# A change to a kernel

A Trainium2 kernel in raw Bass. Each change is traced through the code before it is run; then its result is given, and at the end why.

## The reference

~~~python
import numpy as np
import jax
import jax.numpy as jnp
def _softmax(x, axis=-1):
    return jax.nn.softmax(x, axis=axis)
def _gelu(x):
    return jax.nn.gelu(x, approximate=True)
def _silu(x):
    return jax.nn.silu(x)
def _sigmoid(x):
    return jax.nn.sigmoid(x)
def _layernorm(x, axis=-1, eps=1e-05):
    m = jnp.mean(x, axis=axis, keepdims=True)
    v = jnp.var(x, axis=axis, keepdims=True)
    return (x - m) / jnp.sqrt(v + eps)
def _scatter_add(tgt, idx, src, axis=0):
    return tgt.at[idx].add(src)
def _segment_sum(src, seg, n):
    return jax.ops.segment_sum(src, seg, n)
kernel_name = 'mk_decoder_preln_d1_seqx_r4_526f86'
def setup_inputs(seed: int=0):
    np.random.seed(seed)
    _w = jnp.asarray
    def _rec_inputs():
        import jax
        import jax.numpy as jnp
        _rk = jax.random.key(seed)
        x = 7.22e-05 + 1 * jax.random.normal(jax.random.fold_in(_rk, 1), (4, 512, 512), jnp.float32)
        _lenS = 512 - jax.random.randint(jax.random.fold_in(_rk, 7), (4,), 0, max(1, 512 // 4) + 1, jnp.int32)
        _lenS2 = 512 - jax.random.randint(jax.random.fold_in(_rk, 8), (4,), 0, max(1, 512 // 4) + 1, jnp.int32)
        _ctx_2048P = jax.random.normal(jax.random.fold_in(_rk, 11), (4, 16, 512), jnp.float32)
        _ctx_2048c = jax.random.dirichlet(jax.random.fold_in(_rk, 511), 0.3 * jnp.ones((16,), jnp.float32), (4, 512))
        _ctx_2048t = jnp.einsum('bsk,bkd->bsd', _ctx_2048c, _ctx_2048P)
        _ctx_2048t = _ctx_2048t * jax.lax.rsqrt(jnp.mean(jnp.square(_ctx_2048t)) + 1e-12) * 0.953939
        ctx_2048 = 4.13588e-05 + 0.999923 * (_ctx_2048t + 0.3 * jax.random.normal(jax.random.fold_in(_rk, 611), (4, 512, 512), jnp.float32))
        return (x, ctx_2048)
    x, ctx_2048 = _rec_inputs()
    def _L0_attn_setup():
        import jax, jax.numpy as jnp
        import numpy as np
        B, S, D = (2, 512, 512)
        H, G = (32, 8)
        GS = H // G
        HD = D // H
        key = jax.random.key(seed)
        ks = jax.random.split(key, 5)
        x = jax.random.normal(ks[0], (B, S, D), dtype=jnp.float32)
        Wq = jax.random.normal(ks[1], (D, D), dtype=jnp.float32) * 0.02
        Wk = jax.random.normal(ks[2], (G * HD, D), dtype=jnp.float32) * 0.02
        Wv = jax.random.normal(ks[3], (G * HD, D), dtype=jnp.float32) * 0.02
        Wo = jax.random.normal(ks[4], (D, D), dtype=jnp.float32) * 0.02
        return {'x': x, 'Wq': Wq, 'Wk': Wk, 'Wv': Wv, 'Wo': Wo}
    _L0_attn_all = _L0_attn_setup()
    _L0_attn_in = {k: v for k, v in _L0_attn_all.items() if k in ('Wq', 'Wk', 'Wv', 'Wo')}
    del _L0_attn_all
    def _L0_xattn_setup():
        import jax, jax.numpy as jnp
        import numpy as np
        N_HEAD = 8
        key = jax.random.key(seed)
        k1, k2, k3 = jax.random.split(key, 3)
        b, d, m = (4, 256, 512)
        c, n = (256, 512)
        q = jax.random.normal(k1, (b, d, m), dtype=jnp.float32)
        k = jax.random.normal(k2, (d // d * b, d, n), dtype=jnp.float32).reshape(b, d, n)
        v = jax.random.normal(k3, (b, c, n), dtype=jnp.float32)
        return {'q': q, 'k': k, 'v': v}
    _L0_xattn_all = _L0_xattn_setup()
    _L0_xattn_in = {k: v for k, v in _L0_xattn_all.items() if k in ()}
    del _L0_xattn_all
    def _L0_ffn_setup():
        import jax, jax.numpy as jnp
        import numpy as np
        EPS = 1e-05
        def _quant_weight(w):
            scale = jnp.mean(jnp.abs(w)) + EPS
            wq = jnp.clip(jnp.round(w / scale), -1.0, 1.0)
            return (wq, scale)
        def _quant_act(x):
            s = jnp.max(jnp.abs(x), axis=-1, keepdims=True) / 127.0 + EPS
            xq = jnp.clip(jnp.round(x / s), -128.0, 127.0)
            return (xq, s)
        def _qlinear(x, w):
            wq, ws = _quant_weight(w)
            xq, xs = _quant_act(x)
            y = jnp.einsum('bsi,oi->bso', xq, wq)
            return y * xs * ws
        key = jax.random.key(seed)
        k1, k2, k3, k4 = jax.random.split(key, 4)
        H, I = (512, 2048)
        x = jax.random.normal(k1, (4, 1024, H), dtype=jnp.float32)
        w_gate = jax.random.normal(k2, (I, H), dtype=jnp.float32) * (1.0 / np.sqrt(H))
        w_up = jax.random.normal(k3, (I, H), dtype=jnp.float32) * (1.0 / np.sqrt(H))
        w_down = jax.random.normal(k4, (H, I), dtype=jnp.float32) * (1.0 / np.sqrt(I))
        return {'x': x, 'w_gate': w_gate, 'w_up': w_up, 'w_down': w_down}
    _L0_ffn_all = _L0_ffn_setup()
    _L0_ffn_in = {k: v for k, v in _L0_ffn_all.items() if k in ('w_gate', 'w_up', 'w_down')}
    del _L0_ffn_all
    return {'x': x, 'ctx_2048': ctx_2048, 'L0_attn_Wq': _L0_attn_in['Wq'], 'L0_attn_Wk': _L0_attn_in['Wk'], 'L0_attn_Wv': _L0_attn_in['Wv'], 'L0_attn_Wo': _L0_attn_in['Wo'], 'L0_ffn_w_gate': _L0_ffn_in['w_gate'], 'L0_ffn_w_up': _L0_ffn_in['w_up'], 'L0_ffn_w_down': _L0_ffn_in['w_down']}
def reference(x, ctx_2048, L0_attn_Wq, L0_attn_Wk, L0_attn_Wv, L0_attn_Wo, L0_ffn_w_gate, L0_ffn_w_up, L0_ffn_w_down):
    import jax
    import jax.numpy as jnp
    def _L0_attn_ref(x, Wq, Wk, Wv, Wo):
        import jax, jax.numpy as jnp
        import numpy as np
        B, S, D = (2, 512, 512)
        H, G = (32, 8)
        GS = H // G
        HD = D // H
        b, s, _ = x.shape
        q = (x @ Wq.T).reshape(b, s, G, GS, HD)
        k = (x @ Wk.T).reshape(b, s, G, HD)
        v = (x @ Wv.T).reshape(b, s, G, HD)
        scores = jnp.einsum('bqgjd,bkgd->bgjqk', q, k) / np.sqrt(HD).astype(np.float32)
        qpos = jnp.arange(s)
        mask = qpos[:, None] < qpos[None, :]
        scores = jnp.where(mask, -jnp.inf, scores)
        w = jax.nn.softmax(scores, axis=-1)
        ctx = jnp.einsum('bgjqk,bkgd->bqgjd', w, v).reshape(b, s, D)
        return ctx @ Wo.T
    def _L0_xattn_ref(q, k, v):
        import jax, jax.numpy as jnp
        import numpy as np
        N_HEAD = 8
        b, d, m = q.shape
        c = v.shape[1]
        h = N_HEAD
        qh = q.reshape(b * h, d // h, m)
        kh = k.reshape(b * h, d // h, -1)
        vh = v.reshape(b * h, c // h, -1)
        scale = 1.0 / jnp.sqrt(jnp.asarray(d // h, dtype=q.dtype))
        qk = jnp.einsum('bdm,bdn->bmn', qh, kh) * scale
        sm = jax.nn.softmax(qk, axis=-1)
        ret = jnp.einsum('bmn,bcn->bcm', sm, vh)
        return ret.reshape(b, c, m)
    def _L0_ffn_ref(x, w_gate, w_up, w_down):
        import jax, jax.numpy as jnp
        import numpy as np
        EPS = 1e-05
        def _quant_weight(w):
            scale = jnp.mean(jnp.abs(w)) + EPS
            wq = jnp.clip(jnp.round(w / scale), -1.0, 1.0)
            return (wq, scale)
        def _quant_act(x):
            s = jnp.max(jnp.abs(x), axis=-1, keepdims=True) / 127.0 + EPS
            xq = jnp.clip(jnp.round(x / s), -128.0, 127.0)
            return (xq, s)
        def _qlinear(x, w):
            wq, ws = _quant_weight(w)
            xq, xs = _quant_act(x)
            y = jnp.einsum('bsi,oi->bso', xq, wq)
            return y * xs * ws
        gate = jax.nn.silu(_qlinear(x, w_gate))
        up = _qlinear(x, w_up)
        return _qlinear(gate * up, w_down)
    x = x + _L0_attn_ref(_layernorm(x, axis=-1), L0_attn_Wq, L0_attn_Wk, L0_attn_Wv, L0_attn_Wo)
    x = x + _L0_xattn_ref(_layernorm(x, axis=-1), ctx_2048, ctx_2048)
    x = x + _L0_ffn_ref(_layernorm(x, axis=-1), L0_ffn_w_gate, L0_ffn_w_up, L0_ffn_w_down)
    return x
_drawn_inputs = setup_inputs
def setup_inputs(seed=0):
    import zlib
    import numpy as np
    out = dict(_drawn_inputs(seed))
    spreads = {}
    factors = {'L0_attn_Wq': 8.0, 'L0_attn_Wk': 7.743}
    for name, (base, spread) in spreads.items():
        noise = np.random.default_rng([zlib.crc32(name.encode()), seed]).standard_normal(out[name].shape)
        drawn = base * np.exp(spread * noise) if base else spread * noise
        out[name] = jnp.asarray(drawn.astype(out[name].dtype))
    for name, factor in factors.items():
        out[name] = (out[name] * factor).astype(out[name].dtype)
    return out
~~~

## The kernel

This version passes the check below. Parts that the changes do not touch are left out, as marked.

~~~python
import numpy as np
import concourse.bass as bass
from concourse import mybir
from contextlib import ExitStack
F32 = mybir.dt.float32
F32R = mybir.dt.float32r
BF16 = mybir.dt.bfloat16
ALU = mybir.AluOpType
ACT = mybir.ActivationFunctionType
AX = mybir.AxisListType
P = 128
BATCH, SEQ, DIM = 4, 512, 512
TOKENS = BATCH * SEQ
TILES = TOKENS // P
TPB = SEQ // P
KD = DIM // P
HEADS, GROUPS, HDIM = 32, 8, 16
GSZ = HEADS // GROUPS
XHEADS, XROWS = 8, 64
FF = 2048
KF = FF // P
LN_EPS = 1e-5
Q_EPS = 1e-5
MAGIC = 12582912.0
NEG = -1e30
LOWEST = -3e38
STACK = 96
UNROLL = 4
XSLOTS = 6
def rounds(eng, n, body, peel=1, drain=1):
    for q in range(n + drain):
        for u in range(UNROLL):
            body(q, u)
def lagged(q, u, lag):
    r, s = (u - lag) // UNROLL, (u - lag) % UNROLL
    return q + r, s, UNROLL * (q + r) + s
def live(i, n):
    return not isinstance(i, int) or 0 <= i < n
def due(value):
    return not isinstance(value, int) or value > 0
class Store:
    def __init__(self, nc, ctx, phase, sems_ctx):
        self.nc, self.ctx, self.phase, self.sems_ctx = nc, ctx, phase, sems_ctx
    def sb(self, name, shape, dt=F32):
        return self.ctx.enter_context(self.nc.sbuf_tensor(f"{self.phase}_{name}", shape, dt))
    def ps(self, name, shape, dt=F32):
        return self.ctx.enter_context(self.nc.psum_tensor(f"{self.phase}_{name}", shape, dt))
    def sem(self, name):
        return self.sems_ctx.enter_context(self.nc.semaphore(f"{self.phase}_{name}"))
    def sems(self, name, n=UNROLL):
        return [self.sem(f"{name}{k}") for k in range(n)]
def project_qkv(nc, io, scr, keep):
    with ExitStack() as ctx:
        m = Store(nc, ctx, "a", keep["semaphores"])
        NQ = DIM // P
        NT = NQ + 1
        W = DIM + 2 * P
# ... lines 58 to 63 left out
        parts = m.sb("parts", [P, NT, 3, SEQ], BF16)
        rest = m.sb("rest", [P, 2, SEQ])
        wst = m.sb("wst", [P, 3, FF]); absjunk = m.sb("absjunk", [P, 2, FF], BF16)
# ... lines 67 to 70 left out
        pv = m.ps("pv", [P, TPB, P])
        wraw_in, wof_in = m.sem("wraw_in"), m.sem("wof_in")
        consts, ident_z = m.sem("consts"), m.sem("ident_z")
        ones_set = m.sem("ones_set")
# ... lines 75 to 81 left out
        wst_in = m.sems("wst_in", 3)
        abs_done, total, scaled = m.sem("abs_done"), m.sem("total"), m.sem("scaled")
        block = ctx.enter_context(nc.Block())
# ... lines 85 to 98 left out
            def body(b, more):
                for t in range(NT):
                    sp.wait_ge(part_l, NT * b + t + 1)
                    sp.wait_ge(part_m, NT * b + t + 1)
                    sp.wait_ge(part_h, NT * b + t + 1)
                    if t < NQ:
                        dst = scr["qp"][:, bass.ds(DIM * b + P * t, P), :]
                    else:
                        dst = scr["kp"][:, bass.ds(P * b, P), :]
                    sp.dma_start(dst.rearrange("s r c -> r s c"), parts[:, t, :, :]).then_inc(parts_out[t], 16)
                    if more and t in (1, 2, 3):
                        load_ffn(b + 1, t - 1)
# ... lines 111 to 121 left out
        def _(pool):
# ... lines 123 to 143 left out
            def body(b):
# ... lines 145 to 217 left out
        def _(dve):
# ... lines 219 to 227 left out
                    dve.sem_inc(keep["dve_passed"], 1)
# ... lines 229 to 272 left out
            nc.vector.reduce_sum(tsum[:], pv[:, 0, 0:3 * BATCH].rearrange("p (w b) -> p w b", w=3), AX.X).then_inc(scaled, 1)
            dve.wait_ge(scaled, 1)
            nc.vector.tensor_scalar(keep["wscale"][:], tsum[:], 1.0 / (FF * DIM), Q_EPS, ALU.mult, ALU.add).then_inc(scaled, 1)
            dve.wait_ge(scaled, 2)
            nc.vector.reciprocal(keep["winv"][:], keep["wscale"][:])
        @block.tensor
        def _(pe):
            pe.wait_ge(consts, 1)
            pe.wait_ge(ones_set, 1)
            def turn(b, k):
                if due(KD * b + k - 1):
                    pe.wait_ge(lo_done, KD * b + k - 1)
                for t in range(TPB):
                    last = nc.tensor.transpose(tr[k % 2][:, t * P:(t + 1) * P], xn[:, t, k * P:(k + 1) * P],
                                               keep["ident"][:])
                last.then_inc(transposed, 1)
            def turn_v(b):
                pe.wait_ge(v_read, b + 1)
                for t in range(TPB):
                    last = nc.tensor.transpose(pv[:, t, :], vts[:, t * P:(t + 1) * P], keep["ident"][:])
                last.then_inc(v_turned, 1)
            def tile(b, t):
# ... lines 295 to 297 left out
                elif b > 0:
                    pe.wait_ge(rest_done, NT * (b - 1) + t + 1)
                bank = pj[t][:] if t < NT else pv[:].rearrange("p t c -> p (t c)")
                n = 0
                for k in range(KD):
                    for wp, xp in ((whi, xhi), (whi, xlo), (wlo, xhi)):
                        last = nc.tensor.matmul(bank, wp[:, k, t * P:(t + 1) * P], xp[:, b % 2, k, :], start=n == 0,
                                                stop=n == 3 * KD - 1)
                        n += 1
                last.then_inc(projected if t < NT else v_projected, 1)
            pe.wait_ge(normed, TPB)
            for k in range(KD):
                turn(0, k)
            pe.wait_ge(w_split, 1)
            for b in range(BATCH):
                more = b + 1 < BATCH
                pe.wait_ge(lo_done, KD * (b + 1))
                tile(b, 0)
                if b > 0:
                    turn_v(b - 1)
                tile(b, 1)
                tile(b, 2)
                if more:
                    pe.wait_ge(normed, TPB * (b + 2))
                    turn(b + 1, 0)
                    turn(b + 1, 1)
                tile(b, 3)
                if more:
                    turn(b + 1, 2)
                    turn(b + 1, 3)
                tile(b, 4)
                tile(b, 5)
            turn_v(BATCH - 1)
            pe.wait_ge(abs_done, 3 * BATCH)
            pe.wait_ge(v_kept, BATCH)
            nc.tensor.matmul(pv[:, 0, 0:3 * BATCH], ones[:], asum[:].rearrange("p w b -> p (w b)"), start=True,
# ... lines 334 to 340 stand in the diff
        ks = m.sb("ks", [P, UNROLL, SEQ], BF16)
        width = [SEQ - kb * P for kb in range(TPB)]
# ... lines 343 to 594 stand in the diff
                     io["ctx"][bass.ds(XROWS * head, XROWS), :]).then_inc(keep["k_in"][slot], 16)
def load_query_rows(sp, scr, keep, slot, head):
    for half in range(2):
        sp.dma_start(keep["qh"][half * XROWS:(half + 1) * XROWS, slot, :].bitcast(F32),
                     scr["xh"][bass.ds(XROWS * head, XROWS), :]).then_inc(keep["q_in"][slot], 16)
    sp.dma_start(keep["ql"][0:XROWS, slot, :].bitcast(F32), scr["xl"][bass.ds(XROWS * head, XROWS), :]).then_inc(keep["q_in"][slot], 16)
def output_projection(nc, io, scr, keep):
    with ExitStack() as ctx:
        m = Store(nc, ctx, "c", keep["semaphores"])
        o = m.sb("o", [P, UNROLL, DIM]); x = m.sb("x", [P, UNROLL, DIM])
        hi = m.sb("hi", [P, 2, KD, P], F32R); lo = m.sb("lo", [P, 2, KD, P], F32R)
        x1 = m.sb("x1", [P, UNROLL, DIM]); xn = m.sb("xn", [P, 2, DIM])
        xh = m.sb("xh", [P, UNROLL, DIM], F32R); xl = m.sb("xl", [P, UNROLL, DIM], F32R)
        stats = m.sb("stats", [P, 2, 6]); mv = m.sb("mv", [P, 2, 2]); rstd = m.sb("rstd", [P, 2])
        veps = m.sb("veps", [P, 2]); veps_done = m.sem("veps_done")
        tr = [m.ps(f"tr{k}", [P, KD, P]) for k in range(2)]; pj = [m.ps(f"pj{k}", [P, DIM]) for k in range(2)]
        ox_in, stored = m.sems("ox_in"), m.sems("stored")
        turned, hi_done, lo_done, projected = (m.sem(s) for s in ("turned", "hi_done", "lo_done", "projected"))
        x1_done, stat_done, aggr_done, rstd_done, normed = (m.sem(s) for s in ("x1_done", "stat", "aggr", "rstd", "normed"))
        xh_done, xl_done = m.sem("xh_done"), m.sem("xl_done")
        block = ctx.enter_context(nc.Block())
        @block.sync
        def _(sp):
            def body(q, u):
                i = UNROLL * q + u
                if live(i, TILES):
                    if due(i - UNROLL + 1):
                        sp.wait_ge(turned, i - UNROLL + 1)
                    sp.dma_start(o[:, u, :], scr["o"][bass.ds(P * i, P), :]).then_inc(ox_in[u], 16)
                    if due(i - UNROLL + 1):
                        sp.wait_ge(x1_done, i - UNROLL + 1)
                    sp.dma_start(x[:, u, :], io["x"][bass.ds(P * i, P), :]).then_inc(ox_in[u], 16)
            rounds(sp, TILES // UNROLL, body, drain=0)
            for i in range(2):
                load_context_rows(sp, io, keep, i, i)
            for s in range(UNROLL * XROWS // P):
                sp.wait_ge(stored[s], 48)
            for i in range(UNROLL):
                load_query_rows(sp, scr, keep, i, i)
        @block.gpsimd
        def _(pool):
            def body(q, u):
                _, s, j = lagged(q, u, 1)
                if live(j, TILES):
                    s = s % 2
                    pool.wait_ge(aggr_done, j + 1)
                    pool.sem_inc(keep["pool_passed"], 1)
                    nc.gpsimd.tensor_scalar(veps[:, s:s + 1], mv[:, s, 1:2], LN_EPS, None, ALU.add).then_inc(veps_done, 1)
                    pool.wait_ge(veps_done, j + 1)
                    nc.gpsimd.tensor_tensor(rstd[:, s:s + 1], veps[:, s:s + 1], keep["minus_half"][:, 0:1],
                                            ALU.pow).then_inc(rstd_done, 1)
            rounds(pool, TILES // UNROLL, body)
        @block.scalar
        def _(act):
            def body(q, u):
                i = UNROLL * q + u
                if live(i, TILES):
                    act.wait_ge(turned, i + 1)
# ... lines 653 to 670 left out
        def _(dve):
            def body(q, u):
# ... lines 673 to 687 left out
                    dve.sem_inc(keep["dve_passed"], 1)
# ... lines 689 to 701 left out
        def _(pe):
            def body(q, u):
                i = UNROLL * q + u
                if live(i, TILES):
# ... lines 706 to 708 left out
                    for k in range(KD):
                        last = nc.tensor.transpose(tr[u % 2][:, k, :], o[:, u, k * P:(k + 1) * P], keep["ident"][:])
                    last.then_inc(turned, 1)
                r, s, j = lagged(q, u, 1)
                if live(j, TILES):
# ... lines 714 to 717 left out
                    for k in range(KD):
                        for xp, wp in ((hi, "wo_hi"), (hi, "wo_lo"), (lo, "wo_hi")):
                            last = nc.tensor.matmul(pj[s % 2][:], xp[:, s % 2, k, :], keep[wp][:, k, :], start=n == 0,
# ... lines 721 to 724 left out
def cross_attention(nc, io, scr, keep):
    STEPS = BATCH * XHEADS
    PAIRS = STEPS // 2
    H = XROWS
    SCALE = float(XROWS) ** -0.5
    BANKS = 3
    with ExitStack() as ctx:
# ... lines 732 to 738 left out
        mx = m.sb("mx", [P, 2, KD]); mrow = m.sb("mrow", [KD, UNROLL, P], F32R)
        rden = m.sb("rden", [P, 2, DIM]); y = m.sb("y", [P, 2, DIM]); x1 = m.sb("x1", [P, 2, DIM]); x2 = m.sb("x2", [P, 2, DIM])
        p1 = [m.ps(f"p1{k}", [P, DIM]) for k in range(BANKS)]
        p2 = [m.ps(f"p2{k}", [P, DIM]) for k in range(BANKS)]
        pn = m.ps("pn", [P, DIM]); pd = m.ps("pd", [P, DIM])
        k_in, q_in, vt_in, m_in = keep["k_in"], keep["q_in"], m.sems("vt_in", 2), m.sems("m_in")
# ... lines 745 to 747 left out
        p1_full, p1_used = m.sem("p1_full"), m.sem("p1_used")
        scores, exps, halved, totalled, summed, weighted = (m.sem(s) for s in ("scores", "exps", "halved", "totalled", "summed", "weighted"))
        rden_done, y_done, x2_done = m.sem("rden_done"), m.sem("y_done"), m.sem("x2_done")
        block = ctx.enter_context(nc.Block())
# ... lines 752 to 758 left out
        TURNED = 1
        def p1_before(i, k):
            if isinstance(i, int):
                return max(5 * i + k - 1, 0) if i < STEPS else 5 * STEPS - 1
            return 5 * i + k - 1
        def p1_bank(u, k):
            return p1[(5 * u + k) % BANKS]
        def p1_through_turned(i):
            return 5 * STEPS if isinstance(i, int) and i == STEPS - 1 else p1_before(i + 1, TURNED) + 1
        def use_of(block_index):
            return block_index if block_index == 0 else block_index + 1
        @block.sync
        def _(sp):
            def body(q, u):
# ... lines 773 to 866 left out
                def maximum(n):
                    if live(i1, STEPS):
                        dve.wait_ge(p1_full, p1_before(i1, use_of(n)) + 1)
                        nc.vector.reduce_max(mx[:, s1 % 2, n:n + 1], p1_bank(u, use_of(n))[:], AX.X).then_inc(p1_used, 1)
# ... lines 871 to 916 left out
                def first_scores(n):
                    if not live(i1, STEPS):
                        return
                    if n == 0:
                        pe.wait_ge(q_in[s1], 48 * (r1 + 1))
                        pe.wait_ge(kl_done, i1 + 1)
                    k = use_of(n)
                    near = 5 * u + k < 2 or isinstance(i1, int) and i1 == 0
                    before = p1_before(i1, k) - (1 if near else 2)
                    if due(before):
                        pe.wait_ge(p1_used, before)
                    nc.tensor.matmul(p1_bank(u, k)[:], qh[:, s1, n * P:(n + 1) * P], kk[:, s1, :], start=True,
                                     stop=True).then_inc(p1_full, 1)
# ... lines 930 to 944 left out
                def turn_maxima():
                    if live(i2, STEPS):
                        pe.wait_ge(p1_used, 5 * i2 + 4)
                        nc.tensor.transpose(p1_bank(u, TURNED)[0:KD, 0:P], mx[:, s2 % 2, :], keep["ident"][:]).then_inc(p1_full, 1)
# ... lines 949 to 959 left out
                def weigh(nb):
                    if not live(pr, PAIRS):
                        return
                    if nb == 0:
                        if due(pr):
                            pe.wait_ge(y_done, pr)
                        pe.wait_ge(vt_in[slots[0] // 2], 32 * (q if u == 2 else q - 1))
                    for a in slots:
                        last = nc.tensor.matmul(pn[a % 2 * H:(a % 2 + 1) * H, :], vt[:, a, nb, :], probs[:, a, nb, :],
                                                start=nb == 0, stop=nb == KD - 1, skip_group_check=True)
                    if nb == KD - 1:
                        last.then_inc(weighted, 1)
# ... lines 972 to 983 left out
    BANKS = 3
# ... lines 985 to 1002 left out
        S = {n: m.sem(n + "_ok") for n in names}
        block = ctx.enter_context(nc.Block())
        LAST = TILES + 4
# ... lines 1006 to 1147 left out
                    dve.sem_inc(keep["dve_passed"], 1)
# ... lines 1149 to 1195 left out
                        last = nc.tensor.matmul(pd[j % 2][:], ht[:, j % 2, k, :], keep["wd"][:, k, :], start=k == 0, stop=k == KF - 1)
                    last.then_inc(S["down"], 1)
def decoder(nc, io, out):
    scr = {
        "qp": nc.dram_tensor("q_parts", (3, TOKENS, SEQ), BF16).ap(),
        "kp": nc.dram_tensor("k_parts", (3, BATCH * P, SEQ), BF16).ap(),
        "o": nc.dram_tensor("attn_out", (TOKENS, DIM), F32).ap(),
# ... lines 1203 to 1208 left out
        def sb(name, shape, dt=F32):
            return ctx.enter_context(nc.sbuf_tensor(name, shape, dt))
        def sems(name, n):
            return [ctx.enter_context(nc.semaphore(f"{name}{k}")) for k in range(n)]
        keep = {
            "semaphores": ctx,
            "dve_passed": ctx.enter_context(nc.semaphore("dve_passed")), "pool_passed": ctx.enter_context(nc.semaphore("pool_passed")),
            "ident": sb("ident", [P, P]), "identb": sb("identb", [P, P], BF16), "ones64": sb("ones64", [P, XROWS]),
            "mask_qk": sb("mask_qk", [P, SEQ], BF16), "mask_kq": sb("mask_kq", [P, GSZ, P], BF16),
            "wscale": sb("wscale", [P, 3]), "winv": sb("winv", [P, 3]), "minus_half": sb("minus_half", [P, TPB]), "wo_hi": sb("wo_hi", [P, KD, DIM], F32R), "wo_lo": sb("wo_lo", [P, KD, DIM], F32R),
# ... lines 1219 to 1221 left out
        keep.update(wg=sb("wg", [P, KD, FF], BF16), wu=sb("wu", [P, KD, FF], BF16), wd=sb("wd", [P, KF, DIM], BF16))
        self_attention(nc, io, scr, keep)
        keep.update(k2=sb("k2", [P, 2, DIM]), qh=sb("qh", [P, UNROLL, DIM], F32R), ql=sb("ql", [P, UNROLL, DIM], F32R),
                    k_in=sems("k_in", 2), q_in=sems("q_in", UNROLL))
        output_projection(nc, io, scr, keep)
        keep.update(ffn_x=sb("ffn_x", [P, XSLOTS, DIM]), ffn_x_in=sems("ffn_x_in", UNROLL))
# ... lines 1228 to 1248 left out
    io = {k: nc.dram_tensor(f"in_{k}", a.shape, mybir.dt.from_np(a.dtype), kind="ExternalInput").ap() for k, a in arrays.items()}
# ... lines 1250 to 1253 left out
~~~

## The check

Each version is built for the chip and then run in the instruction-level simulator with its race detector on. The run must end, and the outputs must be finite and agree with the reference within bounds. A version can fail by a data race, a semaphore race, a deadlock, NaN or inf, wrong values, a read of memory that it has not written, or a refusal by the build. The simulator fills memory that was never written with NaN and refuses most reads of bytes that still belong to an earlier tile.

## Change 1, to the kernel above

~~~diff
--- before.py
+++ after.py
@@ -334,7 +334,7 @@
                              stop=True).then_inc(total, 1)
 def self_attention(nc, io, scr, keep):
     STEPS = BATCH * GROUPS
-    BANKS = 3
+    BANKS1, BANKS2 = 4, 3
     with ExitStack() as ctx:
         m = Store(nc, ctx, "b", keep["semaphores"])
         qs = m.sb("qs", [P, UNROLL, GSZ, SEQ], BF16)
@@ -343,252 +343,234 @@
         at = [GSZ * sum(width[:kb]) for kb in range(TPB)]
         probs = m.sb("probs", [P, 2, GSZ * sum(width)])
         mx = m.sb("mx", [P, 2, GSZ * TPB]); mrow = m.sb("mrow", [GSZ * TPB, UNROLL, 2, P], BF16)
-        junk = m.sb("junk", [P, UNROLL, SEQ], BF16)
-        vs = m.sb("vs", [P, 2, TPB, 2 * HDIM])
+        junk = m.sb("junk", [P, 2 * UNROLL, SEQ], BF16)
         osb = m.sb("osb", [P, 2, SEQ]); rec = m.sb("rec", [P, 2, TPB, GSZ]); o = m.sb("o", [P, UNROLL, TPB, GSZ * HDIM])
-        CH = 2048
+        CH, PART = 2048, 512
         wst = m.sb("wst", [P, 2, CH])
-        p1 = [m.ps(f"p1{k}", [P, SEQ]) for k in range(BANKS)]
-        p2 = [m.ps(f"p2{k}", [P, SEQ]) for k in range(BANKS)]
-        pv = m.ps("pv", [P, SEQ]); pt = m.ps("pt", [P, TPB, GSZ, 2 * HDIM])
+        p1 = [m.ps(f"p1{k}", [P, SEQ]) for k in range(BANKS1)]
+        p2 = [m.ps(f"p2{k}", [P, SEQ]) for k in range(BANKS2)]
+        pv = m.ps("pv", [P, SEQ])
         stacks_in, m_in, o_out = m.sems("stacks_in"), m.sems("m_in"), m.sems("o_out")
         ones_set = m.sem("ones_set")
         p1_full, p1_used = m.sem("p1_full"), m.sem("p1_used")
         m_high = m.sem("m_high")
         scores, exps = m.sem("scores"), m.sem("exps")
-        v_slot, weighted, osb_full = m.sem("v_slot"), m.sem("weighted"), m.sem("osb_full")
-        o_turned, rec_done, o_ready = m.sem("o_turned"), m.sem("rec_done"), m.sem("o_ready")
-        wst_in, wq1, wq2, wq3 = m.sems("wst_in", 2), m.sem("wq1"), m.sem("wq2"), m.sem("wq3")
+        weighted, osb_full = m.sem("weighted"), m.sem("osb_full")
+        rec_done = m.sem("rec_done")
+        wst_in, wq1, wq2 = m.sems("wst_in", 2), m.sem("wq1"), m.sem("wq2")
         block = ctx.enter_context(nc.Block())
+        LAST = STEPS + 5
         BLOCKS = GSZ * TPB
-        USES, TURNED = BLOCKS + 1, 3
-        def use_of(block):
-            return block if block < TURNED else block + 1
-        def p1_bank(u, k):
-            return p1[(USES * u + k) % BANKS]
-        def p1_before(i, k):
-            if isinstance(i, int):
-                if i == 0:
-                    return k if k < TURNED else k - 1
-                if i == STEPS:
-                    return USES * STEPS - 1
-            return USES * i + k - 1
-        def p1_released(i, u, k):
-            near = USES * u + k < 2 or isinstance(i, int) and i == 0
-            return p1_before(i, k) - (1 if near else 2)
         STACK_LOADS = 6
         HEADROWS = GSZ * HDIM
-        EXPS = [(kb, j, SEQ // width[kb]) for kb in range(TPB) for j in range(0, GSZ, SEQ // width[kb])]
+        UNITS = []
+        for j in range(0, GSZ, 2):
+            UNITS += [((j, 0, 0), (j, 2, P)), ((j, 3, 0),), ((j, 1, 0), (j + 1, 1, 2 * P)), ((j + 1, 0, 0), (j + 1, 2, P)), ((j + 1, 3, 0),)]
+        NU = len(UNITS)
+        OUT, TURN = "out", "turn"
+        ORDER = [0, 1, OUT, 2, TURN] + list(range(3, NU))
+        USE = {}
+        for i in range(LAST):
+            for k in ORDER:
+                if 0 <= i - (4 if k == OUT else 1 if k == TURN else 0) < STEPS:
+                    USE[i, k] = len(USE)
+        def p1_bank(i, k):
+            return p1[USE[i, k] % BANKS1]
+        EXPS = []
+        for kb in range(TPB):
+            EXPS.append((kb, 0, GSZ, 0, P))
+            rest = width[kb] - P
+            if rest:
+                EXPS += [(kb, j, SEQ // rest, P, rest) for j in range(0, GSZ, SEQ // rest)]
         EXPS_OF = [sum(e[0] <= kb for e in EXPS) for kb in range(TPB)]
+        NE = len(EXPS)
         def pblock(s, kb):
             return probs[:, s, at[kb]:at[kb] + GSZ * width[kb]].rearrange("p (j w) -> p j w", j=GSZ)
         @block.sync
         def _(sp):
-            def body(q, u):
-                i = UNROLL * q + u
-                if live(i, STEPS):
-                    if due(len(EXPS) * (i - UNROLL + 1)):
-                        sp.wait_ge(scores, len(EXPS) * (i - UNROLL + 1))
+            for i in range(LAST):
+                s, g = i % BATCH, i // BATCH
+                if i < STEPS:
+                    if due(NE * (i - UNROLL + 1)):
+                        sp.wait_ge(scores, NE * (i - UNROLL + 1))
                     first = 0
                     for qpart, count in ((0, 3), (1, 2), (2, 1)):
                         rows = slice(first * HDIM, (first + count) * HDIM)
-                        src = scr["qp"][qpart, bass.ds(DIM * u + HEADROWS * q, HEADROWS), :].rearrange("(r j) c -> r (j c)", r=HDIM)
-                        sp.dma_start(qs[rows, u, :, :].rearrange("p j c -> p (j c)"),
-                                     src.unsqueeze(1).broadcast_to([HDIM, count, GSZ * SEQ])).then_inc(stacks_in[u], 16)
-                        sp.dma_start(ks[rows, u, :], scr["kp"][0:count, bass.ds(P * u + HDIM * q, HDIM), :]
-                                     .rearrange("s r c -> r s c")).then_inc(stacks_in[u], 16)
+                        src = scr["qp"][qpart, bass.ds(DIM * s + HEADROWS * g, HEADROWS), :].rearrange("(r j) c -> r (j c)", r=HDIM)
+                        sp.dma_start(qs[rows, s, :, :].rearrange("p j c -> p (j c)"),
+                                     src.unsqueeze(1).broadcast_to([HDIM, count, GSZ * SEQ])).then_inc(stacks_in[s], 16)
+                        sp.dma_start(ks[rows, s, :], scr["kp"][0:count, bass.ds(P * s + HDIM * g, HDIM), :]
+                                     .rearrange("s r c -> r s c")).then_inc(stacks_in[s], 16)
                         first += count
-                r, s, j = lagged(q, u, 2)
-                if live(j, STEPS):
-                    sp.wait_ge(p1_used, p1_before(j + 1, TURNED) + 1)
+                j = i - 2
+                if 0 <= j < STEPS:
+                    sp.wait_ge(p1_used, USE[j + 1, TURN] + 1)
                     for part in range(2):
-                        sp.dma_start(qs[STACK + part:STACK + part + 1, s, :, :].rearrange("p j c -> p (j c)"),
-                                     mrow[:, s, part, :]).then_inc(m_in[s], 16)
-            rounds(sp, STEPS // UNROLL, body)
+                        sp.dma_start(qs[STACK + part:STACK + part + 1, j % UNROLL, :, :].rearrange("p j c -> p (j c)"),
+                                     mrow[:, j % UNROLL, part, :]).then_inc(m_in[j % UNROLL], 16)
         @block.gpsimd
         def _(pool):
-            n = 0
-            for w, (name, dst) in enumerate((("w_gate", keep["wg"]), ("w_up", keep["wu"]), ("w_down", keep["wd"]))):
-                flat = dst[:].rearrange("p k n -> p (k n)")
-                inv = keep["winv"][:, w:w + 1]
-                chunks = KD * FF // CH
-                def quantise(c, s, count):
-                    out = flat[:, bass.ds(CH * c, CH)]
-                    nc.gpsimd.tensor_scalar(wst[:, s, :], wst[:, s, :], inv, MAGIC, ALU.mult, ALU.add).then_inc(wq1, 1)
-                    pool.wait_ge(wq1, count + 1)
-                    nc.gpsimd.tensor_scalar(out, wst[:, s, :], MAGIC, None, ALU.subtract).then_inc(wq2, 1)
-                    pool.wait_ge(wq2, count + 1)
-                    nc.gpsimd.tensor_scalar(out, out, 1.0, -1.0, ALU.min, ALU.max).then_inc(wq3, 1)
-                def load(c, s, count):
-                    if due(count - 1):
-                        pool.wait_ge(wq2, count - 1)
-                    pool.dma_start(wst[:, s, :], io[name][:, bass.ds(CH * c, CH)]).then_inc(wst_in[s], 16)
-                base = w * chunks
-                if w == 0:
-                    pool.wait_ge(stacks_in[0], 16 * STACK_LOADS)
-                load(0, 0, base)
-                for c in range(chunks):
-                    if c + 1 < chunks:
-                        load(c + 1, (c + 1) % 2, base + c + 1)
-                    pool.wait_ge(wst_in[c % 2], 16 * ((base + c) // 2 + 1))
-                    quantise(c, c % 2, base + c)
+            weights = (("w_gate", keep["wg"]), ("w_up", keep["wu"]), ("w_down", keep["wd"]))
+            LOADS = KD * FF // CH
+            PARTS = CH // PART
+            def load(c):
+                w, name = c // LOADS, weights[c // LOADS][0]
+                if due(PARTS * (c - 1)):
+                    pool.wait_ge(wq2, PARTS * (c - 1))
+                pool.dma_start(wst[:, c % 2, :], io[name][:, bass.ds(CH * (c % LOADS), CH)]).then_inc(wst_in[c % 2], 16)
+            def quantise(t):
+                c, part = divmod(t, PARTS)
+                if part == 0:
+                    if c + 1 < 3 * LOADS:
+                        load(c + 1)
+                    pool.wait_ge(wst_in[c % 2], 16 * (c // 2 + 1))
+                w = c // LOADS
+                raw = wst[:, c % 2, PART * part:PART * (part + 1)]
+                start = CH * (c % LOADS) + PART * part
+                out = weights[w][1][:].rearrange("p k n -> p (k n)")[:, start:start + PART]
+                nc.gpsimd.tensor_scalar(raw, raw, keep["winv"][:, w:w + 1], MAGIC, ALU.mult, ALU.add).then_inc(wq1, 1)
+                pool.wait_ge(wq1, t + 1)
+                nc.gpsimd.tensor_scalar(out, raw, MAGIC, None, ALU.subtract).then_inc(wq2, 1)
+                pool.wait_ge(wq2, t + 1)
+                nc.gpsimd.tensor_scalar(out, out, 1.0, -1.0, ALU.min, ALU.max)
+            pool.wait_ge(stacks_in[0], 16 * STACK_LOADS)
+            load(0)
+            for t in range(3 * LOADS * PARTS):
+                quantise(t)
         @block.scalar
         def _(act):
-            def body(q, u):
-                _, s2, i2 = lagged(q, u, 2)
-                _, s3, i3 = lagged(q, u, 3)
+            for i in range(LAST):
+                j, j3, j4 = i - 2, i - 3, i - 4
                 def exponential(n):
-                    if not live(i2, STEPS):
+                    if not 0 <= j < STEPS:
                         return
-                    kb, j0, nj = EXPS[n]
-                    w = width[kb]
-                    if n == 0 and due(i2 - 1):
-                        act.wait_ge(weighted, i2 - 1)
-                    act.wait_ge(scores, len(EXPS) * i2 + n + 1)
-                    nc.scalar.activation(pblock(s2 % 2, kb)[:, j0:j0 + nj, :],
-                                         p2[(len(EXPS) * s2 + n) % BANKS][:, 0:nj * w].rearrange("p (j c) -> p j c", j=nj),
+                    kb, j0, nj, c, w = EXPS[n]
+                    if n == 0 and due(j - 1):
+                        act.wait_ge(weighted, j - 1)
+                    act.wait_ge(scores, NE * j + n + 1)
+                    nc.scalar.activation(pblock(j % 2, kb)[:, j0:j0 + nj, c:c + w],
+                                         p2[(NE * j + n) % BANKS2][:, 0:nj * w].rearrange("p (j c) -> p j c", j=nj),
                                          ACT.Exp, scale=float(HDIM) ** -0.5).then_inc(exps, 1)
-                for n in range(8):
+                for n in range(5):
                     exponential(n)
-                if live(i3, STEPS):
-                    act.wait_ge(weighted, i3 + 1)
-                    if due(i3 - 1):
-                        act.wait_ge(o_turned, i3 - 1)
-                    nc.scalar.activation(osb[:, s3 % 2, :], pv[:], ACT.Copy).then_inc(osb_full, 1)
-                for n in range(8, len(EXPS)):
+                if 0 <= j3 < STEPS:
+                    act.wait_ge(weighted, j3 + 1)
+                    if due(j3 - 1):
+                        act.wait_ge(p1_full, USE[j3 + 2, OUT] + 1)
+                    nc.scalar.activation(osb[:, j3 % 2, :], pv[:], ACT.Copy).then_inc(osb_full, 1)
+                for n in range(5, NE):
                     exponential(n)
-                r, s, i = lagged(q, u, 4)
-                if live(i, STEPS):
-                    act.wait_ge(o_ready, i + 1)
-                    act.dma_start(scr["o"][SEQ * s:SEQ * (s + 1), bass.ds(HEADROWS * r, HEADROWS)].rearrange("(t p) c -> p t c", p=P),
+                if 0 <= j4 < STEPS:
+                    s, g = j4 % BATCH, j4 // BATCH
+                    act.wait_ge(p1_used, USE[i, OUT] + 1)
+                    act.dma_start(scr["o"][SEQ * s:SEQ * (s + 1), bass.ds(HEADROWS * g, HEADROWS)].rearrange("(t p) c -> p t c", p=P),
                                   o[:, s, :, :]).then_inc(o_out[s], 16)
-            rounds(act, STEPS // UNROLL, body, peel=2)
             for s in range(UNROLL):
                 act.wait_ge(o_out[s], 16 * (STEPS // UNROLL))
         @block.vector
         def _(dve):
             nc.vector.memset(ks[STACK:P, :, :], 1.0).then_inc(ones_set, 1)
-            def body(q, u):
-                i = UNROLL * q + u
-                r1, s1, i1 = lagged(q, u, 1)
-                r2, s2, i2 = lagged(q, u, 2)
-                r4, s4, i4 = lagged(q, u, 4)
-                def maximum(block):
-                    if not live(i, STEPS):
-                        return
-                    qt, k = block % TPB, use_of(block)
-                    w = (qt + 1) * P
-                    dve.wait_ge(p1_full, p1_before(i, k) + 1)
-                    dve.sem_inc(keep["dve_passed"], 1)
-                    nc.vector.tensor_tensor_reduce(out=junk[:, block % UNROLL, 0:w], in0=p1_bank(u, k)[:, 0:w],
-                                                   in1=keep["mask_qk"][:, SEQ - w:], scale=1.0, scalar=LOWEST,
-                                                   op0=ALU.add, op1=ALU.max, accum_out=mx[:, u % 2, block:block + 1]).then_inc(p1_used, 1)
-                for block in range(TURNED):
-                    maximum(block)
-                if live(i1, STEPS):
-                    bank = p1_bank(u, TURNED)[0:BLOCKS, 0:P]
-                    dve.wait_ge(p1_full, p1_before(i, TURNED) + 1)
-                    if due(32 * r1):
-                        dve.wait_ge(m_in[s1], 32 * r1)
-                    nc.vector.tensor_scalar(mrow[:, s1, 0, :], bank, -1.0, None, ALU.mult).then_inc(m_high, 1)
-                    dve.wait_ge(m_high, i1 + 1)
-                    nc.vector.scalar_tensor_tensor(out=mrow[:, s1, 1, :], in0=bank, scalar=-1.0, in1=mrow[:, s1, 0, :],
-                                                   op0=ALU.mult, op1=ALU.subtract).then_inc(p1_used, 1)
-                for block in range(TURNED, BLOCKS):
-                    maximum(block)
-                    if block == 8 and live(i4, STEPS):
-                        dve.wait_ge(o_turned, i4 + 1)
-                        nc.vector.reciprocal(rec[:, s4 % 2, :, :], pt[:, :, :, HDIM]).then_inc(rec_done, 1)
-                    if block == 10 and live(i4, STEPS):
-                        dve.wait_ge(rec_done, i4 + 1)
-                        if due(16 * r4):
-                            dve.wait_ge(o_out[s4], 16 * r4)
-                        nc.vector.tensor_tensor(o[:, s4, :, :].rearrange("p t (j d) -> p t j d", j=GSZ), pt[:, :, :, 0:HDIM],
-                                                rec[:, s4 % 2, :, :].unsqueeze(3).broadcast_to([P, TPB, GSZ, HDIM]),
-                                                ALU.mult).then_inc(o_ready, 1)
-                    if block == 13 and live(i2, STEPS):
-                        if due(i2 - 1):
-                            dve.wait_ge(weighted, i2 - 1)
-                        nc.vector.tensor_scalar(vs[:, s2 % 2, :, :], keep["v"][:, bass.ds(GROUPS * s2 + r2, 1), :, :].rearrange("p o t d -> p (o t) d"),
-                                                1.0, None, ALU.mult).then_inc(v_slot, 1)
-            rounds(dve, STEPS // UNROLL, body, peel=2)
+            for i in range(LAST):
+                for k in ORDER:
+                    if (i, k) not in USE:
+                        continue
+                    bank = p1_bank(i, k)
+                    dve.wait_ge(p1_full, USE[i, k] + 1)
+                    if k == OUT:
+                        j = i - 4
+                        turned = bank[:].rearrange("p (t j d) -> p t j d", t=TPB, j=GSZ)
+                        nc.vector.reciprocal(rec[:, j % 2, :, :], turned[:, :, :, HDIM]).then_inc(rec_done, 1)
+                        dve.wait_ge(rec_done, j + 1)
+                        if due(16 * (j // UNROLL)):
+                            dve.wait_ge(o_out[j % UNROLL], 16 * (j // UNROLL))
+                        nc.vector.tensor_tensor(o[:, j % UNROLL, :, :].rearrange("p t (j d) -> p t j d", j=GSZ), turned[:, :, :, 0:HDIM],
+                                                rec[:, j % 2, :, :].unsqueeze(3).broadcast_to([P, TPB, GSZ, HDIM]),
+                                                ALU.mult).then_inc(p1_used, 1)
+                    elif k == TURN:
+                        j = i - 1
+                        maxima = bank[0:BLOCKS, 0:P]
+                        if due(32 * (j // UNROLL)):
+                            dve.wait_ge(m_in[j % UNROLL], 32 * (j // UNROLL))
+                        nc.vector.tensor_scalar(mrow[:, j % UNROLL, 0, :], maxima, -1.0, None, ALU.mult).then_inc(m_high, 1)
+                        dve.wait_ge(m_high, j + 1)
+                        nc.vector.scalar_tensor_tensor(out=mrow[:, j % UNROLL, 1, :], in0=maxima, scalar=-1.0, in1=mrow[:, j % UNROLL, 0, :],
+                                                       op0=ALU.mult, op1=ALU.subtract).then_inc(p1_used, 1)
+                    else:
+                        for n, (j, qt, c) in enumerate(UNITS[k]):
+                            w, col = (qt + 1) * P, TPB * j + qt
+                            dve.sem_inc(keep["dve_passed"], 1)
+                            best = nc.vector.tensor_tensor_reduce(out=junk[:, 2 * ((NU * i + k) % BANKS1) + n, 0:w], in0=bank[:, c:c + w],
+                                                                  in1=keep["mask_qk"][:, SEQ - w:], scale=1.0, scalar=LOWEST,
+                                                                  op0=ALU.add, op1=ALU.max, accum_out=mx[:, i % 2, col:col + 1])
+                        best.then_inc(p1_used, 1)
         @block.tensor
         def _(pe):
-            def body(q, u):
-                i = UNROLL * q + u
-                _, s1, i1 = lagged(q, u, 1)
-                r2, s2, i2 = lagged(q, u, 2)
-                _, s3, i3 = lagged(q, u, 3)
-                _, s4, i4 = lagged(q, u, 4)
-                if isinstance(i, int) and i == 0:
-                    pe.wait_ge(ones_set, 1)
-                def first_scores(block):
-                    if not live(i, STEPS):
+            pe.wait_ge(ones_set, 1)
+            for i in range(LAST):
+                j2, j3, j4 = i - 2, i - 3, i - 4
+                def bank_free(k):
+                    if due(USE[i, k] - BANKS1 + 1):
+                        pe.wait_ge(p1_used, USE[i, k] - BANKS1 + 1)
+                def first_scores(k):
+                    if not i < STEPS:
                         return
-                    j, qt = divmod(block, TPB)
-                    w, k = (qt + 1) * P, use_of(block)
-                    if block == 0:
-                        pe.wait_ge(stacks_in[u], 16 * STACK_LOADS * (q + 1))
-                    if due(p1_released(i, u, k)):
-                        pe.wait_ge(p1_used, p1_released(i, u, k))
-                    nc.tensor.matmul(p1_bank(u, k)[:, 0:w], qs[0:STACK, u, j, qt * P:(qt + 1) * P], ks[0:STACK, u, 0:w],
-                                     start=True, stop=True).then_inc(p1_full, 1)
+                    s = i % UNROLL
+                    if k == 0:
+                        pe.wait_ge(stacks_in[s], 16 * STACK_LOADS * (i // UNROLL + 1))
+                    bank_free(k)
+                    for j, qt, c in UNITS[k]:
+                        w = (qt + 1) * P
+                        last = nc.tensor.matmul(p1_bank(i, k)[:, c:c + w], qs[0:STACK, s, j, qt * P:(qt + 1) * P], ks[0:STACK, s, 0:w],
+                                                start=True, stop=True)
+                    last.then_inc(p1_full, 1)
                 def turn_maxima():
-                    if live(i1, STEPS):
-                        pe.wait_ge(p1_used, p1_released(i, u, TURNED) if live(i, STEPS) else p1_before(i, TURNED))
-                        nc.tensor.transpose(p1_bank(u, TURNED)[0:BLOCKS, 0:P], mx[:, s1 % 2, :], keep["ident"][:]).then_inc(p1_full, 1)
+                    if 0 <= i - 1 < STEPS:
+                        pe.wait_ge(p1_used, USE[i - 1, NU - 1] + 1)
+                        bank_free(TURN)
+                        nc.tensor.transpose(p1_bank(i, TURN)[0:BLOCKS, 0:P], mx[:, (i - 1) % 2, :], keep["ident"][:]).then_inc(p1_full, 1)
+                def turn_outputs():
+                    if 0 <= j4 < STEPS:
+                        pe.wait_ge(osb_full, j4 + 1)
+                        bank_free(OUT)
+                        for t in range(TPB):
+                            last = nc.tensor.transpose(p1_bank(i, OUT)[:, t * P:(t + 1) * P], osb[:, j4 % 2, t * P:(t + 1) * P], keep["ident"][:])
+                        last.then_inc(p1_full, 1)
                 def second_scores(n):
-                    if not live(i2, STEPS):
+                    if not 0 <= j2 < STEPS:
                         return
-                    kb, j0, nj = EXPS[n]
-                    w = width[kb]
-                    unit = len(EXPS) * s2 + n
+                    kb, j0, nj, c, w = EXPS[n]
+                    s, unit = j2 % UNROLL, NE * j2 + n
                     if n == 0:
-                        pe.wait_ge(m_in[s2], 32 * (r2 + 1))
-                    read = len(EXPS) * i2 + n - (1 if unit < 2 else 2)
-                    if due(read):
-                        pe.wait_ge(exps, read)
-                    bank = p2[unit % BANKS][:, 0:nj * w]
-                    nc.tensor.matmul(bank, ks[0:STACK + 2, s2, kb * P:(kb + 1) * P], qs[0:STACK + 2, s2, j0:j0 + nj, kb * P:],
-                                     start=True, stop=False)
-                    nc.tensor.matmul(bank.rearrange("p (j c) -> p j c", j=nj)[:, :, 0:P], keep["identb"][:],
-                                     keep["mask_kq"][:, 0:nj, :], start=False, stop=True).then_inc(scores, 1)
-                def weigh(kb, part=0, parts=1):
-                    if not live(i3, STEPS):
+                        pe.wait_ge(m_in[s], 32 * (j2 // UNROLL + 1))
+                    if due(unit - BANKS2 + 1):
+                        pe.wait_ge(exps, unit - BANKS2 + 1)
+                    bank = p2[unit % BANKS2][:, 0:nj * w]
+                    last = nc.tensor.matmul(bank, ks[0:STACK + 2, s, kb * P:(kb + 1) * P],
+                                            qs[0:STACK + 2, s, j0:j0 + nj, kb * P + c:kb * P + c + w], start=True, stop=c > 0)
+                    if c == 0:
+                        last = nc.tensor.matmul(bank, keep["identb"][:], keep["mask_kq"][:].rearrange("p j c -> p (j c)"), start=False, stop=True)
+                    last.then_inc(scores, 1)
+                def weigh(kb):
+                    if not 0 <= j3 < STEPS:
                         return
-                    if kb == 0 and part == 0:
-                        if due(i3):
-                            pe.wait_ge(osb_full, i3)
-                        pe.wait_ge(v_slot, i3 + 1)
-                    if part == 0:
-                        pe.wait_ge(exps, len(EXPS) * i3 + EXPS_OF[kb])
-                    w = width[kb] // parts
+                    if kb == 0 and due(j3):
+                        pe.wait_ge(osb_full, j3)
+                    pe.wait_ge(exps, NE * j3 + EXPS_OF[kb])
+                    v = keep["v"][:, GROUPS * (j3 % BATCH) + j3 // BATCH, kb, :]
                     for j in range(GSZ):
-                        last = nc.tensor.matmul(pv[2 * HDIM * j:2 * HDIM * (j + 1), kb * P + part * w:kb * P + (part + 1) * w],
-                                                vs[:, s3 % 2, kb, :], pblock(s3 % 2, kb)[:, j, part * w:(part + 1) * w],
+                        last = nc.tensor.matmul(pv[2 * HDIM * j:2 * HDIM * (j + 1), kb * P:], v, pblock(j3 % 2, kb)[:, j, :],
                                                 start=kb == 0, stop=kb == TPB - 1, skip_group_check=True)
                     if kb == TPB - 1:
                         last.then_inc(weighted, 1)
-                def turn_outputs():
-                    if not live(i4, STEPS):
-                        return
-                    pe.wait_ge(osb_full, i4 + 1)
-                    if due(i4):
-                        pe.wait_ge(o_ready, i4)
-                    for t in range(TPB):
-                        last = nc.tensor.transpose(pt[:, t, :, :].rearrange("p j d -> p (j d)"), osb[:, s4 % 2, t * P:(t + 1) * P],
-                                                   keep["ident"][:])
-                    last.then_inc(o_turned, 1)
-                S, W = second_scores, weigh
-                behind = (((S, 0),), ((turn_outputs,),), ((S, 1),), ((S, 2),), ((W, 0),), ((S, 3),), ((S, 4),), ((W, 1, 0, 2),),
-                          ((S, 5),), ((W, 1, 1, 2),), ((S, 6),), ((S, 7),), ((W, 2),), ((W, 3), (S, 8),), ((S, 9),), ((S, 10),))
-                for block in range(BLOCKS):
-                    if block == TURNED:
-                        turn_maxima()
-                    first_scores(block)
-                    for step, *args in behind[block]:
-                        step(*args)
-            rounds(pe, STEPS // UNROLL, body, peel=2)
+                F, S, W = first_scores, second_scores, weigh
+                F(0); S(0); F(1); S(1)
+                turn_outputs()
+                F(2); S(2)
+                turn_maxima()
+                F(3); S(3)
+                F(4); S(4)
+                W(0); W(1); W(2); W(3)
+                F(5); S(5); F(6); S(6); F(7); S(7); F(8); S(8); F(9); S(9); S(10)
 def load_context_rows(sp, io, keep, slot, head):
     for half in range(2):
         sp.dma_start(keep["k2"][half * XROWS:(half + 1) * XROWS, slot, :],
~~~

### Trace

Step 1. Inventory, in diff order.
- Constants: `BANKS` becomes `BANKS1, BANKS2 = 4, 3`.
- Buffers: `junk` doubles to 8 slots. `vs` and `pt` go, `p1` has 4 banks, `p2` has 3, and `pv` stays.
- Semaphores: `v_slot`, `o_turned`, `o_ready` and `wq3` go.
- Tables: `UNITS`, `ORDER` and `USE` number the p1 uses. `EXPS` is split into diagonal and rest blocks.
- SP: same loads; the `mrow` DMA waits on `USE[j + 1, TURN] + 1`.
- Pool: quantisation in 512-column parts, third op without an increment.
- ACT: new exp shapes; osb and output waits move to `p1_full` and `p1_used`.
- DVE: walks `ORDER`, one or two maxima per bank; output division reads a p1 bank.
- PE: packed first scores, outputs turned into p1, `keep["v"]` read directly, `weigh` unsplit.

Step 2. PSUM and SBUF space. Each p1, p2 and pv tensor is 512 fp32, one bank: 4+3+1 = 8, exactly the eight banks. In SBUF, junk grows by 4 KiB and vs gives back 1 KiB. The phase's own buffers are about 94 KiB: qs 16, ks 4, probs 40, mrow 2, junk 8, osb 4, o 4, wst 16. The visible keep tensors add 48 for FFN weights, 16 for wo, and small masks. The unseen part cannot be added, but the growth is 3 KiB and the printed sum leaves wide room below 208 KiB.

Step 3. Do the units cover all blocks? For j=0: (0,0) at 0 width 128 with (0,2) at 128 width 384, ending at 512; (0,3) width 512; (0,1) at 0 and (1,1) at 256, width 256 each; (1,0) with (1,2); (1,3). The same for j=2 gives NU=10 and all 16 pairs. `col = TPB * j + qt` covers mx columns 0..15, in the order which the flat `(j c)` DMA into qs row 96 needs. No hole in mx remains.

Step 4. Two `start=True` matmuls share one bank. The Trainium skill's PSUM page says that the second clears the bits, not the data, over the bank. Each is a single-matmul group at disjoint columns with nothing accumulated later, so the values stand.

Step 5. Does USE match PE and DVE order? PE issues F0, F1, OUT, F2, TURN, F3..F9, and ORDER is identical. i=0: uses 0..9. i=1: F0=10, F1=11, F2=12, TURN=13, F3=14, F9=20. i=4 is the first with OUT. i=32 has OUT then TURN; i=33..35 have OUT only; i=36 has none. The total is 320+32+32 = 384. Each unit, OUT and TURN increments `p1_full` once, and DVE increments `p1_used` once per use. For use U, `bank_free` waits for U-3, so use U-4, the earlier holder of the bank, is finished. Use 4 waits for 1 and use 13 for 10. The counts fit.

Step 6. The increment sits on the second of two maxima (`best.then_inc(p1_used, 1)`). Could the first still be reading the bank? The tensor page calls the VectorE queue strict FIFO; the two stream through one pipeline, so the second's completion is behind the first's. The pair writes different junk slots and different mx columns, so neither depends on the other. The Trainium skill does not give a completion order for DVE in so many words; this remains the small residue.

Step 7. Junk reuse. The index is `2 * ((NU * i + k) % BANKS1) + n`. Unit 4 reuses slot 0 of unit 0. The DVE wait on `p1_full` for a use U follows PE's wait for all uses up to U-4, and the unit four earlier is at least four uses back. The reuse is therefore ordered through PE, both with and without OUT/TURN between. The mx slot i%2 is rewritten at i+2; DVE passed the TURN use of i+1 before that, whose `p1_full` means that the transpose has read it.

Step 8. TURN reads mx of step i-1 after `USE[i - 1, NU - 1] + 1`. At i=1 this is 10, all ten units. DVE writes mrow behind `m_in` 32*(j//4), and the second op waits on `m_high` j+1. SP waits for the TURN count: j=0 at i=2 waits for USE[1,TURN]+1 = 14. The last, j=31 at i=33, uses USE[32,TURN], which exists. Rows 96 and 97 of the slot are free, since SP at iteration j waited for `NE * (j - 3)` scores.

Step 9. Second scores. kb=0: (0,0,4,0,128) and four of width 384; kb=1: one and two of 256; kb=2: one and one of 128 times 4; kb=3: one. NE = 5+3+2+1 = 11 and EXPS_OF = [5,8,10,11]. PE calls S(0)..S(10). Every moving operand is at most 512 columns. For c=0, the bank has 4*128 columns and the flattened mask 512, which agree; start/stop is True/False then False/True. For c>0 every query is beyond the key block, so no mask is due. Unit u waits for exps u-2, freeing the bank of u-3. The ACT output slices tile each pblock fully: 0:128 and 128:width.

Step 10. `weigh` with `v = keep["v"][:, GROUPS * (j3 % BATCH) + j3 // BATCH, kb, :]`. j3=5 gives 8*1+1 = 9, the removed copy's index for s=1, r=1. The four heads write quadrants 32j, so `start` at kb=0 clears one quadrant each, and it covers all 512 columns. Is the dtype that of probs, F32? The declaration of `keep["v"]` is in a left-out line. The old copy could have cast; the printed lines show fp32 transposes feeding it and a multiplication by 1.0 with a run-time-style index, which suggests a mere staging copy, but does not prove it. v was written in the earlier block, whose end already orders `winv` for Pool, so its bytes are complete.

Step 11. ACT and osb. Writing slot j3%2 waits for `p1_full` at USE[j3+2, OUT]+1, the turn of j3-2; at j3=2 the key is (4, OUT), which exists, and `due(j3 - 1)` skips j3=0 and 1. PE reads osb after `osb_full` j4+1, and overwrites pv after `osb_full` j3. probs slot j%2 waits for `weighted` j-1, so j-2 is done.

Step 12. Output. The turned bank has column 128t+32j+d, matching "(t j d)" with d=32. Reciprocal reads d=16 and `rec_done` j+1 is waited. The multiply writes o slot j%4 behind `o_out` 16*(j//4), and the final wait is 128 = 8 stores. The ACT store waits for USE[i,OUT]+1. Both DVE ops take one PSUM tensor, the other operand being SBUF. rec slot reuse at j+2 is past many waits that follow the earlier `p1_used`.

Step 13. Is there a cycle? In iteration i, ACT does exps 0..4 (S0..S4), then waits for `weighted` i-2, which PE issues after S(4) using exps of the previous iteration. S(5) needs three exps of this step, S(7) five, S(8) six, the last after the osb copy. ACT's end wait needs DVE's OUT of i, which PE issued before W. PE S(0) needs `m_in` of i-2, sent by SP at i after TURN of i-1. SP's load at i needs scores from PE iteration i-2. Every edge points backwards.

Step 14. Pool. There are 12 loads of 4 parts. `load(c)` waits for wq2 ≥ 4(c-1), so both parts' readers of load c-2 are done; `load(2)` at t=4 waits for 4. The wst_in wait is 16*(c//2+1). Ops two and three are each separated by a wait. The third op's lost increment had no waiter in the printed phase code, and the block end covers later readers.

Step 15. Weighing. No fault appears in the counts, bank reuse, coverage or tail. The riskiest new access is DVE/PE sharing of the four p1 banks with turned outputs, closed by `pe.wait_ge(p1_used, USE[i, k] - BANKS1 + 1)`. What remains is the unseen dtype of `keep["v"]` and the single increment on a pair of maxima. The forecast is a pass.

Verdict before the run: it passes the check (chance of passing: 87 in 100).

### Result

The version passed the check. It also gave the right result on a Trainium2 chip.

## Why change 1 passed

A near version produced NaN or inf:

~~~text
NonfiniteError: dt.float32@b_p20_set:[[512, 128], [1, 512]]_acted has 84 nonfinite elements, 0.128173828125%
~~~

From that version to this one (the hunks that bear on the fault; 7 others are left out):

~~~diff
--- before.py
+++ after.py
@@ -377,5 +377,10 @@
         def p1_bank(i, k):
             return p1[USE[i, k] % BANKS1]
-        EXPS = [(kb, j, SEQ // width[kb]) for kb in range(TPB) for j in range(0, GSZ, SEQ // width[kb])]
+        EXPS = []
+        for kb in range(TPB):
+            EXPS.append((kb, 0, GSZ, 0, P))
+            rest = width[kb] - P
+            if rest:
+                EXPS += [(kb, j, SEQ // rest, P, rest) for j in range(0, GSZ, SEQ // rest)]
         EXPS_OF = [sum(e[0] <= kb for e in EXPS) for kb in range(TPB)]
         NE = len(EXPS)
@@ -431,20 +434,8 @@
                 pool.wait_ge(wq2, t + 1)
                 nc.gpsimd.tensor_scalar(out, out, 1.0, -1.0, ALU.min, ALU.max)
-            def mask(j, kb):
-                if not 0 <= j < STEPS:
-                    return
-                pool.wait_ge(exps, NE * j + EXPS_OF[kb])
-                block_qk = pblock(j % 2, kb)[:, :, 0:P]
-                nc.gpsimd.affine_select(out=block_qk, in_=block_qk, compare_op=ALU.is_ge, fill=0.0, base=0,
-                                        pattern=[[0, GSZ], [1, P]], channel_multiplier=-1).then_inc(masked, 1)
             pool.wait_ge(stacks_in[0], 16 * STACK_LOADS)
             load(0)
-            for i in range(LAST):
-                mask(i - 3, 2)
-                mask(i - 3, 3)
-                quantise(2 * i)
-                mask(i - 2, 0)
-                quantise(2 * i + 1)
-                mask(i - 2, 1)
+            for t in range(3 * LOADS * PARTS):
+                quantise(t)
         @block.scalar
         def _(act):
@@ -454,12 +445,12 @@
                     if not 0 <= j < STEPS:
                         return
-                    kb, j0, nj = EXPS[n]
+                    kb, j0, nj, c, w = EXPS[n]
                     if n == 0 and due(j - 1):
                         act.wait_ge(weighted, j - 1)
                     act.wait_ge(scores, NE * j + n + 1)
-                    nc.scalar.activation(pblock(j % 2, kb)[:, j0:j0 + nj, :],
-                                         p2[(NE * j + n) % BANKS2][:, 0:nj * width[kb]].rearrange("p (j c) -> p j c", j=nj),
+                    nc.scalar.activation(pblock(j % 2, kb)[:, j0:j0 + nj, c:c + w],
+                                         p2[(NE * j + n) % BANKS2][:, 0:nj * w].rearrange("p (j c) -> p j c", j=nj),
                                          ACT.Exp, scale=float(HDIM) ** -0.5).then_inc(exps, 1)
-                for n in range(7):
+                for n in range(5):
                     exponential(n)
                 if 0 <= j3 < STEPS:
@@ -555,6 +545,10 @@
                     if due(unit - BANKS2 + 1):
                         pe.wait_ge(exps, unit - BANKS2 + 1)
-                    nc.tensor.matmul(p2[unit % BANKS2][:, 0:nj * width[kb]], ks[0:STACK + 2, s, kb * P:(kb + 1) * P],
-                                     qs[0:STACK + 2, s, j0:j0 + nj, kb * P:], start=True, stop=True).then_inc(scores, 1)
+                    bank = p2[unit % BANKS2][:, 0:nj * w]
+                    last = nc.tensor.matmul(bank, ks[0:STACK + 2, s, kb * P:(kb + 1) * P],
+                                            qs[0:STACK + 2, s, j0:j0 + nj, kb * P + c:kb * P + c + w], start=True, stop=c > 0)
+                    if c == 0:
+                        last = nc.tensor.matmul(bank, keep["identb"][:], keep["mask_kq"][:].rearrange("p j c -> p (j c)"), start=False, stop=True)
+                    last.then_inc(scores, 1)
                 def weigh(kb):
                     if not 0 <= j3 < STEPS:
~~~

The easiest place to break is the diagonal block before `ACT.Exp`. The subtracted maximum comes from `tensor_tensor_reduce` with `mask_qk`, so it covers only causal keys. A future key in the 128-column diagonal may therefore score far above it. The change keeps the mask matmul of the old kernel, now written `keep["identb"][:], keep["mask_kq"][:].rearrange("p j c -> p (j c)"), start=False, stop=True`, which adds the mask in PSUM before the exponential. Columns with `c > 0` lie wholly after the key block and need no mask. The contents of `mask_kq` are in left-out lines, but the name and use fit.

The near version issued the score matmul with `start=True, stop=True` and no mask. It cleared the entries whose key comes after the query only afterwards, with `affine_select` and `fill=0.0` on Pool. The message names `b_p20` and `_acted`, the exponential's output from the first p2 bank. Its 84 elements are 84 of 512 x 128 = 65536, or 0.128173828125%. They are likely inf, from unmasked scores above the causal maximum. The rule comes from the code (exp of an unbounded positive value) and from the check, which refuses nonfinite values even on the way. Whether the later fill would have hidden them on a chip is not run.

The trace in hindsight. The forecast was right. No single step decided it: steps 5, 7, 8, 9, 11 and 13 close the counts, and these recount correctly (384 uses, NE = 11, `EXPS_OF` [5,8,10,11]). Step 9 checked that the mask matmul's shape fits (4*128 = 512) and that `c > 0` needs no mask, but never said that the mask must precede `ACT.Exp`; step 15 named p1 bank sharing as the riskiest access instead.

Step 14 is false in "both parts' readers of load c-2": a load has 2048 // 512 = 4 parts, and the wait `PARTS * (c - 1)` covers all four.

Step 10 rested on a left-out declaration and a guess about the dtype of `keep["v"]`. The result shows that reading it directly did no harm, though the dtype is still not printed, and step 6's pair of maxima under one increment raised no fault in the simulator.

To carry over. When a causal softmax takes its maximum over allowed keys only, and a change splits or moves the masking of the diagonal block, check that the mask is added before the exponential; zeroing afterwards comes too late for a check that refuses nonfinite intermediates.
